# A change to a kernel

A Trainium2 kernel in Tile for eight cores. Each change is traced through the code before it is run; then its result is given, and at the end why.

## The inputs

From the reference program:

~~~python
kernel_name = 'mk_xattn_ffn_d2_seqx_r8_2cc2ec'
~~~

The reference program's inputs, by name, type and shape, before any split over the cores:

~~~text
x: bfloat16 [8, 256, 128]
ctx_768: bfloat16 [8, 256, 96]
L0_xattn_Wq: bfloat16 [128, 1024]
L0_xattn_Wk: bfloat16 [96, 1024]
L0_xattn_Wv: bfloat16 [96, 1024]
L0_xattn_Wo: bfloat16 [1024, 128]
L0_xattn_bo: bfloat16 [128]
L0_ffn_Wg: bfloat16 [8, 128]
L0_ffn_W1: bfloat16 [8, 512, 128]
L0_ffn_b1: bfloat16 [8, 512]
L0_ffn_Wo: bfloat16 [128, 256]
L0_ffn_bo: bfloat16 [128]
L1_xattn_q_w: bfloat16 [128, 128]
L1_xattn_q_b: bfloat16 [128]
L1_xattn_k_w: bfloat16 [96, 128]
L1_xattn_k_b: bfloat16 [128]
L1_xattn_v_w: bfloat16 [96, 128]
L1_xattn_v_b: bfloat16 [128]
L1_xattn_ln_g: bfloat16 [128]
L1_xattn_ln_b: bfloat16 [128]
L1_xattn_tln_g: bfloat16 [96]
L1_xattn_tln_b: bfloat16 [96]
L1_ffn_clip_x: bfloat16 [1]
L1_ffn_clip_down: bfloat16 [1]
L1_ffn_w_gate: bfloat16 [352, 128]
L1_ffn_w_up: bfloat16 [352, 128]
L1_ffn_w_down: bfloat16 [128, 352]
~~~

## The kernel

This version passes the check below.

~~~python
import math
import concourse.bass as bass
import concourse.tile as tile
from concourse import mybir
FP = mybir.dt.float32
BF = mybir.dt.bfloat16
HF = mybir.dt.float16
FR = mybir.dt.float32r
I8 = mybir.dt.int8
ALU = mybir.AluOpType
AF = mybir.ActivationFunctionType
AX = mybir.AxisListType
GROUPS = [list(range(8))]
MAGIC = 12582912.0
BIG = 3.0e38
PE_NS = 0.53
FFN_PREP = 31000.0
class Schedule:
    CROSS = 190
    SIZE = {FP: 4, FR: 4, BF: 2, HF: 2, I8: 1}
    def __init__(self, nc):
        self.eng = {"V": nc.vector, "S": nc.scalar, "G": nc.gpsimd, "T": nc.tensor}
        self.ops = []
        self.hist = {}
        self.heat = None
        self.floor = 0.0
        self.cols = {}
    def box(self, ap):
        sz = self.SIZE[ap.dtype]
        (ps, pn), free = ap.ap[0], ap.ap[1:]
        p0, c0 = divmod(int(ap.offset), ps) if ps else (0, int(ap.offset))
        n = 1 + sum((k - 1) * abs(st) for st, k in free)
        return ap.tensor.name, p0, p0 + pn, c0 * sz, (c0 + n) * sz
    def add(self, engines, costs, emit, writes, reads, ready=0.0, join=False):
        i = len(self.ops) - join
        deps = self.ops[i][3] if join else {}
        wide = engines == "T"
        for aps, wr in ((reads, False), (writes, True)):
            for ap in aps:
                name, p0, p1, c0, c1 = self.box(ap)
                if wide and wr:
                    p0, p1, c0, c1 = 0, 128, 0, 1 << 30
                live = self.hist.setdefault(name, [])
                for j, jw, q0, q1, d0, d1 in live:
                    if j != i and (wr or jw) and p0 < q1 and q0 < p1 and c0 < d1 and d0 < c1:
                        deps[j] = deps.get(j, False) or (jw and not wr) or (jw and wr)
        for aps, wr in ((reads, False), (writes, True)):
            for ap in aps:
                name, p0, p1, c0, c1 = self.box(ap)
                live = self.hist[name]
                if wr:
                    live[:] = [h for h in live if h[0] == i or not (p0 <= h[2] and h[3] <= p1 and c0 <= h[4] and h[5] <= c1)]
                live.append((i, wr, p0, p1, c0, c1))
        if join:
            e, c, first = self.ops[i][:3]
            def both(x):
                first(x)
                emit(x)
            self.ops[i] = (e, {k: c[k] + costs[k] for k in c}, both, deps, ready)
        else:
            self.ops.append((engines, costs, emit, deps, max(ready, self.floor)))
        return i
    def loaded(self, ap, t):
        self.add("D", {"D": 0.0}, None, [ap], [], ready=t)
    def issue(self):
        n = len(self.ops)
        succ = [[] for _ in range(n)]
        indeg = [0] * n
        for i, op in enumerate(self.ops):
            for j in op[3]:
                succ[j].append(i)
                indeg[i] += 1
        prio = [0.0] * n
        for i in reversed(range(n)):
            engines, costs = self.ops[i][:2]
            prio[i] = min(costs.values()) + max((prio[k] + 120 for k in succ[i]), default=0.0)
        free = {e: 0.0 for e in "VSGTD"}
        end, on = [0.0] * n, [None] * n
        ready = {i for i in range(n) if not indeg[i]}
        order = []
        def start(i, e):
            t = max(free[e], self.ops[i][4])
            for j, raw in self.ops[i][3].items():
                if on[j] != e:
                    lat = 0 if on[j] == "D" else self.CROSS
                else:
                    lat = 127 if raw and e in "VGS" else 0
                t = max(t, end[j] + lat)
            return t
        while ready:
            best = None
            for i in ready:
                for e in self.ops[i][0]:
                    t = start(i, e)
                    key = (t, -prio[i])
                    if best is None or key < best[0]:
                        best = (key, i, e)
            (t, _), i, e = best
            for k in ready:
                if e in self.ops[k][0] and k != i and prio[k] > prio[i] + 1:
                    tk = start(k, e)
                    if tk < t + 0.35 * self.ops[i][1][e]:
                        i, t = k, tk
            on[i] = e
            end[i] = free[e] = t + self.ops[i][1][e]
            order.append((t, i))
            ready.remove(i)
            for k in succ[i]:
                indeg[k] -= 1
                if not indeg[k]:
                    ready.add(k)
        last, owed = 0.0, 0.0
        for t, i in order:
            if on[i] == "T" and self.heat is not None:
                fill, begin, rate = self.heat
                if t > begin and last > begin:
                    owed += rate * (t - last)
                    m = max(0, min(math.ceil(owed / 128), int(0.85 * (t - last) / (128 * PE_NS))))
                    owed -= 128 * m
                    for _ in range(m):
                        fill()
                last = end[i]
                owed = max(-300.0, owed + rate * (end[i] - t) - self.cols[i])
            if self.ops[i][2] is not None:
                self.ops[i][2](on[i])
        self.ops, self.hist = [], {}
        return max(end)
class Recorder:
    WRITES = ("out", "accum_out")
    def __init__(self, sched, e):
        self.sched, self.e, self.open = sched, e, None
    def __getattr__(self, method):
        def call(*args, **kw):
            writes = [kw[k] for k in self.WRITES if kw.get(k) is not None]
            rest = list(args)
            if "out" not in kw:
                writes.append(rest.pop(0))
            reads = [a for a in rest + [v for k, v in kw.items() if k not in self.WRITES] if isinstance(a, bass.AP)]
            if method == "matmul" and not kw["start"]:
                reads.append(writes[0])
            cost = cost_ns(self.e, method, writes[0], reads, kw)
            def emit(e):
                getattr(self.sched.eng[e], method)(*args, **kw)
            join = False
            if method == "matmul":
                join = not kw["start"] and self.open == (len(self.sched.ops), self.sched.box(writes[0]))
            i = self.sched.add(self.e, {self.e: cost}, emit, writes, reads, join=join)
            if self.e == "T":
                k = (kw["lhsT"] if method == "matmul" else kw["in_"]).shape[0]
                self.sched.cols[i] = self.sched.cols.get(i, 0.0) + int(math.prod(writes[0].shape[1:])) * k / 128
            if method == "matmul":
                self.open = None if kw["stop"] else (len(self.sched.ops), self.sched.box(writes[0]))
        return call
def cost_ns(e, method, out, reads, kw):
    n = max(int(math.prod(out.shape[1:])), max((int(math.prod(r.shape[1:])) for r in reads), default=1) if e != "T" else 1)
    psum = any("PSUM" in str(r.space) for r in reads)
    two = out.dtype in (BF, HF) and all(r.dtype in (BF, HF) for r in reads if int(math.prod(r.shape[1:])) > 1)
    if e == "T":
        lhsT = kw["lhsT"] if method == "matmul" else kw["in_"]
        rhs = kw["rhs"] if method == "matmul" else kw["identity"]
        cols = int(math.prod(rhs.shape[1:]))
        weights = int(math.prod(lhsT.shape[1:]))
        c = (cols * (4 if lhsT.dtype is FP else 1) + (weights if lhsT.dtype in (FR, FP) else 0)) * PE_NS
        return c * (0.5 if lhsT.shape[0] <= 64 and cols >= 100 else 1)
    if e == "S":
        return (52 if psum else 93) + 0.834 * n + (94 if kw.get("accum_out") is not None or isinstance(kw.get("bias"), bass.AP) else 0)
    if e == "V":
        if method == "memset":
            return 10 + 0.25 * n
        aps = sum(isinstance(kw.get(k), bass.AP) for k in ("scalar1", "scalar2"))
        rate = 0.52 if (two or not psum) and method in ("tensor_copy", "tensor_scalar") else 1.04
        return 64 + rate * n + 60 * (aps == 2) + (50 if psum and n <= 8 else 0)
    if method == "memset":
        return 30 + 0.85 * n
    if kw.get("op") is ALU.pow:
        return 350 + 160 * n
    if method == "tensor_tensor":
        return 57 + 1.9 * n
    if method == "tensor_scalar":
        return 110 + 1.2 * n
    return 110 + 0.85 * n
def input_shard_spec():
    b = ("core_a", "core_b", "hbm")
    return {
        "x": (b, None, None),
        "ctx_768": (b, None, None),
        "L0_ffn_W1": (b, None, None),
        "L0_ffn_b1": (b, None),
    }
def kernel(tc, ins, outs):
    nc = tc.nc
    out = outs[0]
    with (
        tc.manual_schedule(),
        tc.tile_pool(name="const", bufs=1) as cp,
        tc.tile_pool(name="psum", bufs=1, space=bass.MemoryType.PSUM) as psp,
    ):
        uid = [0]
        def sb(shape, dt):
            uid[0] += 1
            return cp.tile(shape, dt, name=f"t{uid[0]}", tag=f"t{uid[0]}")
        sched = Schedule(nc)
        V, S, G, T = (Recorder(sched, e) for e in "VSGT")
        bank = {n: psp.tile([128, w], FP, name=n, tag=n) for n, w in (("S0", 1024), ("S1", 1024), ("O0", 512), ("O1", 512), ("M0", 512), ("M1", 512))}
        turn = {}
        def view(t, shape, dt=FP):
            if dt is not FP:
                t = t.bitcast(dt)
            t = t[0 : shape[0], 0 : int(math.prod(shape[1:]))]
            if len(shape) == 3:
                t = t.rearrange("p (a b) -> p a b", b=shape[2])
            elif len(shape) == 4:
                t = t.rearrange("p (a b c) -> p a b c", b=shape[2], c=shape[3])
            elif len(shape) == 5:
                t = t.rearrange("p (a b c d) -> p a b c d", b=shape[2], c=shape[3], d=shape[4])
            return t
        def rotate(key, n):
            turn[key] = turn.get(key, -1) + 1
            return turn[key] % n
        def psS(shape, dt=FP):
            return view(bank[f"S{rotate('S', 2)}"], shape, dt)
        def psO(shape, dt=FP):
            return view(bank[f"O{rotate('O', 2)}"], shape, dt)
        def psM(shape):
            return view(bank[f"M{rotate('M', 2)}"], shape)
        def misc(shape, dt=FP, cls="a"):
            i = {"a": lambda: rotate("a", 2), "b0": lambda: 2, "b1": lambda: 3}[cls]()
            return view(bank[f"M{i // 2}"][:, 256 * (i % 2) : 256 * (i % 2) + 256], shape, dt)
        rot = {}
        def ring(name, shape, dt, n=3):
            if name not in rot:
                rot[name] = [sb(shape, dt) for _ in range(n)]
            return rot[name][rotate("ring" + name, n)]
        x_sb = sb([128, 2, 128], BF)
        c_sb = sb([128, 2, 96], BF)
        wq = sb([128, 1024], BF)
        wk = sb([96, 1024], BF)
        wv = sb([96, 1024], BF)
        wo = sb([128, 8, 128], BF)
        w1s = sb([128, 4, 128], BF)
        b1s = sb([128, 4], BF)
        rows = sb([8, 128], BF)
        wgn = sb([8, 128], BF)
        won = sb([128, 256], BF)
        q_w = sb([128, 128], BF)
        k_w = sb([96, 128], BF)
        v_w = sb([96, 128], BF)
        wgu = sb([128, 6, 128], BF)
        wdn = sb([128, 352], BF)
        bo0 = sb([128, 128], BF)
        bo1 = sb([128, 128], BF)
        vbb = sb([128, 128], BF)
        clips = sb([128, 2], BF)
        sy, sc = nc.sync, nc.scalar
        def bcast_row(t, name):
            sy.dma_start(out=t[:], in_=ins[name].rearrange("(o d) -> o d", o=1).to_broadcast([128, 128]))
        nc.vector.memset(rows[:], 0.0)
        sc.dma_start(out=c_sb[:], in_=ins["ctx_768"][0].rearrange("(p t) d -> p t d", t=2))
        sy.dma_start(out=x_sb[:], in_=ins["x"][0].rearrange("(p t) d -> p t d", t=2))
        sc.dma_start(out=wk[:], in_=ins["L0_xattn_Wk"][:, :])
        sy.dma_start(out=wq[:], in_=ins["L0_xattn_Wq"][:, :])
        sc.dma_start(out=wv[:], in_=ins["L0_xattn_Wv"][:, :])
        sy.dma_start(out=w1s[:], in_=ins["L0_ffn_W1"][0].rearrange("(p c) d -> p c d", c=4))
        sy.dma_start(out=b1s[:], in_=ins["L0_ffn_b1"][0].rearrange("(p c) -> p c", c=4))
        sy.dma_start(out=wo[:], in_=ins["L0_xattn_Wo"].rearrange("(c p) d -> p c d", p=128))
        bcast_row(bo0, "L0_xattn_bo")
        sy.dma_start(out=wgn[:], in_=ins["L0_ffn_Wg"][:, :])
        sy.dma_start(out=k_w[:], in_=ins["L1_xattn_k_w"][:, :])
        sy.dma_start(out=v_w[:], in_=ins["L1_xattn_v_w"][:, :])
        for i, n in enumerate(["q_b", "k_b", "v_b", "ln_g", "ln_b", "tln_g", "tln_b"]):
            a = ins["L1_xattn_" + n]
            if n != "v_b":
                sy.dma_start(out=rows[i : i + 1, 0 : a.shape[0]], in_=a.rearrange("(o d) -> o d", o=1))
        sy.dma_start(out=won[:], in_=ins["L0_ffn_Wo"][:, :])
        bcast_row(bo1, "L0_ffn_bo")
        sy.dma_start(out=q_w[:], in_=ins["L1_xattn_q_w"][:, :])
        bcast_row(vbb, "L1_xattn_v_b")
        for j, n in enumerate(["w_gate", "w_up"]):
            a = ins["L1_ffn_" + n]
            sy.dma_start(out=wgu[:, 3 * j : 3 * j + 2, :], in_=a[0:256, :].rearrange("(c p) d -> p c d", p=128))
            sy.dma_start(out=wgu[0:96, 3 * j + 2, :], in_=a[256:352, :])
        sy.dma_start(out=wdn[:], in_=ins["L1_ffn_w_down"][:, :])
        for j, n in enumerate(["clip_x", "clip_down"]):
            sy.dma_start(out=clips[:, j : j + 1], in_=ins["L1_ffn_" + n].rearrange("(o d) -> o d", o=1).to_broadcast([128, 1]))
        for tile_, t in ((x_sb, 2200), (c_sb, 2800), (wk, 4200), (wq, 3600), (wv, 5200), (w1s, 4900), (b1s, 5000), (wo, 8800), (bo0, 9200), (wgn, 9200), (k_w, 9600), (v_w, 9900), (rows, 12000), (won, 12300), (bo1, 12500), (q_w, 12700), (vbb, 12900), (wgu, 14600), (wdn, 15000), (clips, 15500)):
            sched.loaded(tile_[:], t)
        idf = sb([128, 128], FP)
        idb = sb([128, 128], BF)
        idh = sb([128, 128], HF)
        idr = sb([128, 128], FR)
        G.memset(idf[:], 1.0)
        G.affine_select(out=idf[:], in_=idf[:], pattern=[[-1, 128]], compare_op=ALU.is_equal, fill=0.0, base=0, channel_multiplier=1)
        m4 = sb([128, 1], FP)
        V.memset(m4[:], -4.0)
        warm = sb([128, 1], FP)
        S.activation(out=warm[:], in_=m4[:], func=AF.Exp)
        mhalf = sb([128, 2], FP)
        V.memset(mhalf[:], -0.5)
        ones_row = sb([1, 128], FP)
        V.memset(ones_row[:], 1.0)
        xn1 = sb([128, 2, 128], HF)
        V.memset(xn1[:, :, 127:128], 1.0)
        v65 = sb([128, 2, 16, 65], HF)
        V.memset(v65[:, :, :, 64:65], 1.0)
        v9 = sb([128, 2, 16, 9], HF)
        V.memset(v9[:, :, :, 8:9], 1.0)
        m2p = sb([128, 2, 8], FP)
        V.memset(m2p[:], BIG)
        mk = sb([128, 4, 4], FP)
        mask = sb([128, 4], FP)
        G.memset(mk[:], 1.0)
        G.affine_select(out=mk[:], in_=mk[:], pattern=[[-8, 4], [-32, 4]], compare_op=ALU.is_ge, fill=0.0, base=0, channel_multiplier=1)
        G.affine_select(out=mk[:], in_=mk[:], pattern=[[8, 4], [32, 4]], compare_op=ALU.is_ge, fill=0.0, base=7, channel_multiplier=-1)
        V.tensor_copy(out=idb[:], in_=idf[:])
        V.tensor_copy(out=idh[:], in_=idf[:])
        V.tensor_copy(out=idr[:], in_=idf[:])
        def ln_stats(src, D, ts=(0, 1), twice=False):
            n = len(ts)
            st = sb([128, n, 6], FP)
            mv = sb([128, n, 2], FP)
            for i, t in enumerate(ts):
                V.bn_stats(out=st[:, i, :], in_=src[:, t, 0:D])
                V.bn_aggr(out=mv[:, i, :], in_=st[:, i, :])
            r = sb([128, n], FP)
            ve = sb([128, n], FP)
            a, b = (1.00001, 1e-10) if twice else (1.0, 1e-5)
            V.tensor_scalar(out=ve[:], in0=mv[:, :, 1], scalar1=a, scalar2=b, op0=ALU.mult, op1=ALU.add)
            G.tensor_tensor(out=r[:], in0=ve[:], in1=mhalf[:, 0:n], op=ALU.pow)
            return mv, r
        def ln_apply(dst, src, st, D, ts=(0, 1)):
            mv, r = st
            for i, t in enumerate(ts):
                V.tensor_scalar(out=dst[:, t, 0:D], in0=src[:, t, 0:D], scalar1=mv[:, i, 0:1], scalar2=r[:, i : i + 1], op0=ALU.subtract, op1=ALU.mult)
        keep = {}
        def copy(dst, src):
            costs = {"V": cost_ns("V", "tensor_copy", dst, [src], {}), "S": cost_ns("S", "copy", dst, [src], {})}
            sched.add("VS", costs, lambda e: nc.vector.tensor_copy(out=dst, in_=src) if e == "V" else nc.scalar.copy(out=dst, in_=src), [dst], [src])
        def product(dst, a, b):
            costs = {"V": cost_ns("V", "tensor_tensor", dst, [a, b], {}), "G": cost_ns("G", "tensor_tensor", dst, [a, b], {})}
            sched.add("VG", costs, lambda e: sched.eng[e].tensor_tensor(out=dst, in0=a, in1=b, op=ALU.mult), [dst], [a, b])
        def cast(dst, src):
            costs = {e: cost_ns(e, "tensor_copy", dst, [src], {}) for e in "VSG"}
            sched.add("VSG", costs, lambda e: nc.scalar.copy(out=dst, in_=src) if e == "S" else sched.eng[e].tensor_copy(out=dst, in_=src), [dst], [src])
        def scaled(dst, src, col):
            kw = {"scalar1": col}
            costs = {"V": 163.0, "S": 293.0, "G": 339.0}
            def emit(e):
                if e == "V":
                    nc.vector.tensor_scalar(out=dst, in0=src, scalar1=col, scalar2=None, op0=ALU.mult)
                elif e == "S":
                    nc.scalar.activation(out=dst, in_=src, func=AF.Copy, scale=col)
                else:
                    nc.gpsimd.tensor_scalar(out=dst, in0=src, scalar1=col, scalar2=1.0, op0=ALU.mult, op1=ALU.mult)
            sched.add("VSG", costs, emit, [dst], [src, col])
        def broadcast(dst, src, ns):
            box = {}
            def send(e):
                box["cm"] = tc.collective(replica_groups=GROUPS, shared_outs=[dst], sems=1)
                box["cc"] = box["cm"].__enter__()
                (box["sem"],) = box["cc"].sems
                box["cc"].remote_dma_broadcast_einops(dst, src, remote_sem=box["sem"], repeat="R p f -> S p R f")
            def wait(e):
                box["cc"].wait_inc(box["sem"], 16, acquire=[dst])
                box["cm"].__exit__(None, None, None)
            i = sched.add("G", {"G": 60.0}, send, [dst], [src])
            f = sched.add("D", {"D": ns}, None, [dst], [])
            sched.add("G", {"G": 60.0}, wait, [dst], [])
        cT = sb([96, 256], BF)
        xn = sb([128, 2, 128], HF)
        xnT = sb([128, 256], HF)
        qT = sb([128, 8, 256], HF)
        kT = sb([128, 8, 256], HF)
        def ctxT():
            ps = misc([128, 256], BF)
            for t in range(2):
                T.transpose(out=ps[0:96, t * 128 : t * 128 + 128], in_=c_sb[:, t, :], identity=idb[:])
            copy(cT[:], ps[0:96, :])
        def xT():
            ps = misc([128, 256], HF)
            for t in range(2):
                T.transpose(out=ps[:, t * 128 : t * 128 + 128], in_=xn[:, t, :], identity=idh[:])
            copy(xnT[:], ps[:])
        def evac(E, dst, src):
            copy(dst, src)
        def proj(ps, dst, w, src, c2, E):
            K = src.shape[0]
            for c in range(2):
                cc = 2 * c2 + c
                T.matmul(ps[:, c, :], lhsT=w[0:K, cc * 128 : cc * 128 + 128], rhs=src[0:K, :], start=True, stop=True)
            evac(E, dst[:, 2 * c2 : 2 * c2 + 2, :], ps[:])
        def q(i):
            proj(psM([128, 2, 256]), qT, wq, xnT, i, V)
        def k(i):
            proj(psO([128, 2, 256]), kT, wk, cT, i, S)
        def v(hf, jt, ps):
            T.matmul(ps, lhsT=cT[:, jt * 128 : jt * 128 + 128], rhs=wv[:, hf * 512 : hf * 512 + 512], start=True, stop=True)
            copy(v65[:, jt, 8 * hf : 8 * hf + 8, 0:64], ps.rearrange("p (h d) -> p h d", d=64))
        zero = sb([128, 512], BF)
        V.memset(zero[:], 0.0)
        def heat(n):
            ps = bank["S1"][:, 0:256]
            for i in range(n):
                sched.add("T", {"T": 216.0}, lambda e: nc.tensor.matmul(ps, lhsT=zero[:, 0:128], rhs=zero[:, 0:256], start=True, stop=True), [], [zero[:]])
        OT = sb([128, 8, 2, 128], FR)
        recs = sb([128, 2, 16], FP)
        def scores0(i):
            t, g = divmod(i, 4)
            Sp = psS([128, 2, 2, 2, 128])
            for c2 in range(2):
                for jt in range(2):
                    for hh in range(2):
                        T.matmul(Sp[:, hh, c2, jt, :], lhsT=kT[64 * hh : 64 * hh + 64, 2 * g + c2, jt * 128 : jt * 128 + 128], rhs=qT[64 * hh : 64 * hh + 64, 2 * g + c2, t * 128 : t * 128 + 128], start=True, stop=True)
            P = ring("P", [128, 2, 2, 2, 128], HF)
            S.activation(out=P[:], in_=Sp[:], func=AF.Exp, scale=0.125, bias=m4[:])
            keep["P", i] = P
        def pv0(i):
            t, g = divmod(i, 4)
            P = keep["P", i]
            O = psO([128, 4, 65])
            for h in range(4):
                for jt in range(2):
                    T.matmul(O[:, h, :], lhsT=P[:, h % 2, h // 2, jt, :], rhs=v65[:, jt, 4 * g + h, :], start=(jt == 0), stop=(jt == 1))
            rec = recs[:, t, 4 * g : 4 * g + 4]
            V.reciprocal(out=rec, in_=O[:, :, 64])
            On = ring("On", [128, 4, 64], FR, 4)
            V.tensor_tensor(out=On[:], in0=O[:, :, 0:64], in1=rec.unsqueeze(2).to_broadcast([128, 4, 64]), op=ALU.mult)
            keep["On", i] = On
        def tr0(i):
            t, g = divmod(i, 4)
            On = keep["On", i]
            ps = misc([128, 2, 128], FR)
            for c2 in range(2):
                T.transpose(out=ps[:, c2, :], in_=On[:, 2 * c2 : 2 * c2 + 2, :].rearrange("p h d -> p (h d)"), identity=idr[:])
            copy(OT[:, 2 * g : 2 * g + 2, t, :], ps[:])
        w1T = sb([128, 8, 512], HF)
        w1p = sb([128, 4, 128], HF)
        wgT = sb([128, 16], HF)
        woT = sb([128, 2, 128], BF)
        wor = sb([128, 8, 128], FR)
        xb = sb([128, 2, 128], FP)
        wgd = sb([8, 128], FP)
        wgh = sb([8, 2, 128], HF)
        def w1_prep():
            G.tensor_tensor(out=w1p[:, :, 0:127], in0=w1s[:, :, 0:127], in1=w1s[:, :, 127:128].to_broadcast([128, 4, 127]), op=ALU.subtract)
            G.tensor_copy(out=w1p[:, :, 127], in_=b1s[:])
        mine = sb([128, 2, 4, 64], HF)
        def w1_transpose():
            ps = misc([128, 4, 2, 64], HF)
            for c in range(4):
                T.transpose(out=ps[:, c, :, :].rearrange("p a b -> p (a b)"), in_=w1p[:, c, :], identity=idh[:])
            copy(mine[:].rearrange("p a c b -> p c a b"), ps[:])
        def w1_gather():
            broadcast(w1T[:], mine[:].rearrange("p a c b -> p (a c b)"), 5500.0)
            G.tensor_copy(out=wor[:], in_=wo[:])
            for t in range(2):
                G.tensor_tensor(out=xb[:, t, :], in0=x_sb[:, t, :], in1=bo0[:], op=ALU.add)
        def gate_weights_a():
            V.tensor_scalar(out=wgd[:], in0=wgn[:], scalar1=wgn[:, 127:128], scalar2=None, op0=ALU.subtract)
            V.tensor_copy(out=wgh[:, 0, :], in_=wgd[:])
            V.tensor_tensor(out=wgh[:, 1, :], in0=wgd[:], in1=wgh[:, 0, :], op=ALU.subtract)
        def gate_weights_b():
            ps = misc([128, 16], HF)
            for i in range(2):
                T.transpose(out=ps[:, 8 * i : 8 * i + 8], in_=wgh[:, i, :], identity=idh[0:8, 0:8])
            copy(wgT[:], ps[:])
        def wo_prep():
            wop = sb([128, 4, 64], BF)
            G.tensor_copy(out=wop[:], in_=won[:].rearrange("o (p c) -> o c p", c=4))
            wov = wop[:].rearrange("o c p -> o (c p)")
            ps = misc([128, 2, 128], BF)
            for i in range(2):
                T.transpose(out=ps[:, i, :], in_=wov[:, 128 * i : 128 * i + 128], identity=idb[:])
            copy(woT[:], ps[:])
        x1 = sb([128, 2, 128], FP)
        xn1T = sb([128, 2, 128], HF)
        comb = sb([128, 2, 8], FP)
        csum = sb([128, 2], FP)
        x1b = sb([128, 2, 128], FP)
        diag = sb([128, 2, 8, 128], HF)
        def out0(t):
            ps = misc([128, 128], cls=f"b{t}")
            for c in range(8):
                T.matmul(ps[:], lhsT=OT[:, c, t, :], rhs=wor[:, c, :], start=(c == 0), stop=(c == 7))
            V.tensor_tensor(out=x1[:, t, :], in0=ps[:], in1=xb[:, t, :], op=ALU.add)
            keep["ln1", t] = ln_stats(x1, 128, (t,))
        def norm1(t):
            ln_apply(xn1, x1, keep["ln1", t], 127, (t,))
            ps = misc([128, 128], HF, cls=f"b{t}")
            T.transpose(out=ps[:], in_=xn1[:, t, :], identity=idh[:])
            copy(xn1T[:, t, :], ps[:])
        def gate(t):
            lg = misc([128, 8], cls=f"b{t}")
            for i in range(2):
                T.matmul(lg[:], lhsT=xn1T[:, t, :], rhs=wgT[:, 8 * i : 8 * i + 8], start=(i == 0), stop=(i == 1))
            m8 = sb([128, 8], FP)
            lgs = sb([128, 8], FP)
            V.tensor_copy(out=lgs[:], in_=lg[:])
            V.max(out=m8[:], in_=lgs[:])
            nm = sb([128, 1], FP)
            V.tensor_scalar(out=nm[:], in0=m8[:, 0:1], scalar1=-1.0, scalar2=None, op0=ALU.mult)
            V.tensor_copy(out=m2p[:, t, 0:2], in_=m8[:, 0:2])
            ex = sb([128, 8], FP)
            sm = sb([128, 1], FP)
            S.activation(out=ex[:], in_=lgs[:], func=AF.Exp, bias=nm[:], accum_out=sm[:])
            mr = sb([128, 8], FP)
            V.match_replace(out=mr[:], in_to_replace=m2p[:, t, :], in_values=lgs[:], imm_value=BIG)
            keep["gate", t] = ex, sm, mr
        def gate2(t):
            ex, sm, mr = keep["gate", t]
            exs = sb([128, 8], FP)
            e01 = sb([128, 1], FP)
            V.scalar_tensor_tensor(out=exs[:], in0=mr[:], scalar=BIG, in1=ex[:], op0=ALU.is_equal, op1=ALU.mult)
            V.tensor_reduce(out=e01[:], in_=exs[:], axis=AX.X, op=ALU.add)
            den = sb([128, 1], FP)
            V.scalar_tensor_tensor(out=den[:], in0=sm[:], scalar=1e-9, in1=e01[:], op0=ALU.mult, op1=ALU.add)
            V.reciprocal(out=den[:], in_=den[:])
            V.tensor_scalar(out=comb[:, t, :], in0=exs[:], scalar1=den[:], scalar2=0.5, op0=ALU.mult, op1=ALU.mult)
            for e in range(0, 8, 4):
                G.affine_select(out=diag[:, t, e : e + 4, :], in_=comb[:, t, e : e + 4].unsqueeze(2).to_broadcast([128, 4, 128]), pattern=[[0, 4], [-1, 128]], compare_op=ALU.is_equal, fill=0.0, base=0, channel_multiplier=1)
            G.tensor_tensor(out=csum[:, t : t + 1], in0=e01[:], in1=den[:], op=ALU.mult)
            b1w = sb([128, 128], FP)
            G.tensor_scalar(out=b1w[:], in0=bo1[:], scalar1=csum[:, t : t + 1], scalar2=1.0, op0=ALU.mult, op1=ALU.mult)
            G.tensor_tensor(out=x1b[:, t, :], in0=b1w[:], in1=x1[:, t, :], op=ALU.add)
        gg_ = sb([128, 2, 8, 256], HF)
        def expert(t, e2):
            hp = psS([128, 2, 512])
            for ee in range(2):
                T.matmul(hp[:, ee, :], lhsT=xn1T[:, t, :], rhs=w1T[:, 2 * e2 + ee, :], start=True, stop=True)
            th = ring("th", [128, 2, 256], HF)
            S.activation(out=th[:], in_=hp[:, :, 256:512], func=AF.Tanh, scale=0.5)
            V.scalar_tensor_tensor(out=gg_[:, t, 2 * e2 : 2 * e2 + 2, :], in0=th[:], scalar=1.0, in1=hp[:, :, 0:256], op0=ALU.add, op1=ALU.mult)
        GT = sb([128, 2, 2, 128], HF)
        x2 = sb([128, 2, 128], FP)
        def comb_acc(t, e2):
            if e2 == 0:
                keep["acc", t] = [psO([128, 128]) for c in range(2)]
            for e in (2 * e2, 2 * e2 + 1):
                for c in range(2):
                    T.matmul(keep["acc", t][c][:], lhsT=gg_[:, t, e, c * 128 : c * 128 + 128], rhs=diag[:, t, e, :], start=(e == 0), stop=(e == 7))
        def out_moe(t):
            for c in range(2):
                copy(GT[:, t, c, :], keep["acc", t][c])
            ps = misc([128, 128], cls=f"b{t}")
            for c in range(2):
                T.matmul(ps[:], lhsT=GT[:, t, c, :], rhs=woT[:, c, :], start=(c == 0), stop=(c == 1))
            V.tensor_tensor(out=x2[:, t, :], in0=ps[:], in1=x1b[:, t, :], op=ALU.add)
            keep["ln2", t] = ln_stats(x2, 128, (t,), True)
        cols = sb([128, 8], FP)
        qwr = sb([128, 128], FR)
        kTm = sb([128, 4, 256], FR)
        zc = sb([128, 2, 96], FP)
        zcT = sb([96, 256], FP)
        kwf = sb([96, 128], FP)
        vwf = sb([96, 128], FP)
        def context_a():
            G.tensor_copy(out=kwf[:], in_=k_w[:])
            G.tensor_copy(out=vwf[:], in_=v_w[:])
            V.tensor_reduce(out=mask[:], in_=mk[:], axis=AX.X, op=ALU.max)
            ps = misc([128, 8], BF)
            T.transpose(out=ps[:], in_=rows[:], identity=idb[0:8, 0:8])
            V.tensor_copy(out=cols[:], in_=ps[:])
            ps = misc([128, 256])
            for t in range(2):
                T.transpose(out=ps[0:96, t * 128 : t * 128 + 128], in_=zc[:, t, :], identity=idf[:])
            S.activation(out=zcT[:], in_=ps[0:96, :], func=AF.Identity, scale=cols[0:96, 5:6], bias=cols[0:96, 6:7])
        def context_k():
            ps = misc([128, 256])
            T.matmul(ps[:], lhsT=kwf[:], rhs=zcT[:], start=True, stop=True)
            k1T = sb([128, 256], FP)
            S.activation(out=k1T[:], in_=ps[:], func=AF.Identity, bias=cols[:, 1:2])
            keep["k1T"] = k1T
        def context_mask():
            k1T = keep["k1T"]
            for m in range(4):
                G.tensor_scalar(out=kTm[:, m, :], in0=k1T[:], scalar1=mask[:, m : m + 1], scalar2=1.0, op0=ALU.mult, op1=ALU.mult)
            G.tensor_copy(out=qwr[:], in_=q_w[:])
        def context_v():
            ps = misc([128, 2, 128])
            for jt in range(2):
                T.matmul(ps[:, jt, :], lhsT=zcT[:, jt * 128 : jt * 128 + 128], rhs=vwf[:], start=True, stop=True)
            for jt in range(2):
                copy(v9[:, jt, :, 0:8], ps[:, jt, :].rearrange("p (h d) -> p h d", d=8))
        q1T = sb([128, 2, 128], FR)
        x2b = sb([128, 2, 128], FP)
        x3 = sb([128, 2, 128], FP)
        z2 = sb([128, 2, 128], FP)
        z2T = sb([128, 2, 128], FR)
        def query1(t):
            ln_apply(z2, x2, keep["ln2", t], 128, (t,))
            ps = misc([128, 128], cls=f"b{t}")
            T.transpose(out=ps[:], in_=z2[:, t, :], identity=idf[:])
            V.tensor_scalar(out=z2T[:, t, :], in0=ps[:], scalar1=cols[:, 3:4], scalar2=cols[:, 4:5], op0=ALU.mult, op1=ALU.add)
            G.tensor_tensor(out=x2b[:, t, :], in0=x2[:, t, :], in1=vbb[:], op=ALU.add)
        def query1b(t):
            ps = misc([128, 128], cls=f"b{t}")
            T.matmul(ps[:], lhsT=qwr[:], rhs=z2T[:, t, :], start=True, stop=True)
            V.tensor_scalar(out=q1T[:, t, :], in0=ps[:], scalar1=cols[:, 0:1], scalar2=None, op0=ALU.add)
        def scores1(i):
            t, gp, mp = i // 4, i // 2 % 2, i % 2
            Sp = psS([128, 2, 2, 2, 128])
            for mm in range(2):
                for jt in range(2):
                    for gg in range(2):
                        p0 = 32 * (2 * gp + gg)
                        T.matmul(Sp[:, gg, mm, jt, :], lhsT=kTm[p0 : p0 + 32, 2 * mp + mm, jt * 128 : jt * 128 + 128], rhs=q1T[p0 : p0 + 32, t, :], start=True, stop=True, tile_position=(p0, 0))
            P = ring("P1", [128, 2, 2, 2, 128], BF)
            S.activation(out=P[:], in_=Sp[:], func=AF.Exp, scale=float(1.0 / 8.0**0.5))
            keep["P1", i] = P
        def pv1(i):
            t, gp, mp = i // 4, i // 2 % 2, i % 2
            if i % 4 == 0:
                keep["O1", t] = psO([128, 16, 16])
            O1, P = keep["O1", t], keep["P1", i]
            for gg in range(2):
                for mm in range(2):
                    h = 4 * (2 * gp + gg) + 2 * mp + mm
                    for jt in range(2):
                        T.matmul(O1[:, h, 0:9], lhsT=P[:, gg, mm, jt, :], rhs=v9[:, jt, h, :], start=(jt == 0), stop=(jt == 1))
        z3 = sb([128, 2, 129], FP)
        z3T = sb([128, 2, 128], FP)
        az = sb([128, 2], FP)
        def out1(t):
            O1 = keep["O1", t]
            rec = sb([128, 16], FP)
            V.reciprocal(out=rec[:], in_=O1[:, :, 8])
            at = sb([128, 16, 8], FP)
            V.tensor_tensor(out=at[:], in0=O1[:, :, 0:8], in1=rec[:].unsqueeze(2).to_broadcast([128, 16, 8]), op=ALU.mult)
            V.tensor_tensor(out=x3[:, t, :], in0=at[:].rearrange("p h d -> p (h d)"), in1=x2b[:, t, :], op=ALU.add)
            keep["ln3", t] = ln_stats(x3, 128, (t,))
        def norm3(t):
            ln_apply(z3, x3, keep["ln3", t], 128, (t,))
            V.tensor_reduce(out=az[:, 0:1] if t else z3[:, 1, 128:129], in_=z3[:, t, 0 : 128 + t], axis=AX.X, op=ALU.max, apply_absolute_value=True)
            ps = misc([128, 128], cls=f"b{t}")
            T.transpose(out=ps[:], in_=z3[:, t, 0:128], identity=idf[:])
            copy(z3T[:, t, :], ps[:])
        wsc = sb([128, 7], FP)
        winv = sb([128, 7], FP)
        wguT = sb([128, 6, 128], BF)
        wdT = sb([128, 3, 128], BF)
        sgc = sb([128, 2], FP)
        wr = sb([128, 6, 128], FP)
        wint = sb([128, 6, 128], BF)
        wdr = sb([128, 384], FP)
        wdi = sb([128, 384], BF)
        def ffn_a():
            am = sb([128, 7], FP)
            V.memset(am[:], 1.0)
            for j in range(2):
                V.tensor_reduce(out=am[:, 3 * j : 3 * j + 2], in_=wgu[:, 3 * j : 3 * j + 2, :], axis=AX.X, op=ALU.max, apply_absolute_value=True)
                V.tensor_reduce(out=am[0:96, 3 * j + 2 : 3 * j + 3], in_=wgu[0:96, 3 * j + 2, :], axis=AX.X, op=ALU.max, apply_absolute_value=True)
            V.tensor_reduce(out=am[:, 6:7], in_=wdn[:], axis=AX.X, op=ALU.max, apply_absolute_value=True)
            V.tensor_scalar(out=wsc[:], in0=am[:], scalar1=1.0 / 127.0, scalar2=None, op0=ALU.mult)
            V.reciprocal(out=winv[:], in_=wsc[:])
            V.memset(wint[96:128, 2, :], 0.0)
            V.memset(wint[96:128, 5, :], 0.0)
            V.memset(wdi[:, 352:384], 0.0)
        def ffn_b(j):
            for c in range(3 * j, 3 * j + 3):
                n = 96 if c % 3 == 2 else 128
                G.tensor_scalar(out=wr[0:n, c, :], in0=wgu[0:n, c, :], scalar1=winv[0:n, c : c + 1], scalar2=MAGIC, op0=ALU.mult, op1=ALU.add)
                G.tensor_scalar(out=wint[0:n, c, :], in0=wr[0:n, c, :], scalar1=-MAGIC, scalar2=1.0, op0=ALU.add, op1=ALU.mult)
        def ffn_c():
            G.tensor_scalar(out=wdr[:, 0:352], in0=wdn[:], scalar1=winv[:, 6:7], scalar2=MAGIC, op0=ALU.mult, op1=ALU.add)
            G.tensor_scalar(out=wdi[:, 0:352], in0=wdr[:, 0:352], scalar1=-MAGIC, scalar2=wsc[:, 6:7], op0=ALU.add, op1=ALU.mult)
        def ffn_d():
            for j in range(2):
                ps = misc([128, 3, 128], BF)
                for c in range(3):
                    T.transpose(out=ps[:, c, :], in_=wint[:, 3 * j + c, :], identity=idb[:])
                copy(wguT[:, 3 * j : 3 * j + 3, :], ps[:])
        def ffn_e():
            ps = misc([128, 3, 128], BF)
            for c in range(3):
                T.transpose(out=ps[:, c, :], in_=wdi[:, c * 128 : c * 128 + 128], identity=idb[:])
            copy(wdT[:], ps[:])
            S.activation(out=sgc[:], in_=clips[:], func=AF.Tanh, scale=0.5)
            V.tensor_scalar(out=sgc[:], in0=sgc[:], scalar1=0.5, scalar2=0.5, op0=ALU.mult, op1=ALU.add)
            V.tensor_scalar(out=sgc[:], in0=sgc[:], scalar1=1.0 / 127.0, scalar2=None, op0=ALU.mult)
        def global_scale(a, n, col):
            ps = psO([1, n, 128])
            for i in range(n):
                T.transpose(out=ps[:, i, :], in_=a[:, i : i + 1], identity=idf[:])
            loc = sb([1, 1], FP)
            V.tensor_reduce(out=loc[:], in_=ps[:], axis=AX.XY, op=ALU.max)
            every = sb([1, 8, 1], FP)
            broadcast(every[:], loc[:], 1500.0)
            ps = misc([128, 8])
            T.matmul(ps[:], lhsT=ones_row[:], rhs=every[:].rearrange("p r f -> p (r f)"), start=True, stop=True)
            m = sb([128, 1], FP)
            V.tensor_reduce(out=m[:], in_=ps[:], axis=AX.X, op=ALU.max)
            sc = sb([128, 2], FP)
            V.tensor_scalar(out=sc[:, 0:1], in0=m[:], scalar1=sgc[:, col : col + 1], scalar2=None, op0=ALU.mult)
            V.reciprocal(out=sc[:, 1:2], in_=sc[:, 0:1])
            return sc
        heat(16)
        stx = ln_stats(x_sb, 128)
        ctxT()
        stc = ln_stats(c_sb, 96)
        ln_apply(xn, x_sb, stx, 128)
        k(0)
        k(1)
        xT()
        q(0)
        for jt in range(2):
            v(0, jt, bank[f"S{jt}"][:, 0:512])
        scores0(0)
        q(1)
        k(2)
        scores0(1)
        w1_prep()
        k(3)
        ln_apply(zc, c_sb, stc, 96)
        q(2)
        v(1, 0, psM([128, 512]))
        pv0(0)
        q(3)
        v(1, 1, psM([128, 512]))
        w1_transpose()
        w1_gather()
        scores0(2)
        pv0(1)
        tr0(0)
        scores0(3)
        pv0(2)
        tr0(1)
        gate_weights_a()
        scores0(4)
        pv0(3)
        tr0(2)
        gate_weights_b()
        scores0(5)
        pv0(4)
        tr0(3)
        context_a()
        scores0(6)
        out0(0)
        pv0(5)
        tr0(4)
        context_k()
        scores0(7)
        norm1(0)
        pv0(6)
        tr0(5)
        context_v()
        gate(0)
        expert(0, 0)
        pv0(7)
        tr0(6)
        gate2(0)
        expert(0, 1)
        tr0(7)
        expert(0, 2)
        out0(1)
        comb_acc(0, 0)
        expert(0, 3)
        comb_acc(0, 1)
        comb_acc(0, 2)
        norm1(1)
        comb_acc(0, 3)
        gate(1)
        wo_prep()
        expert(1, 0)
        gate2(1)
        out_moe(0)
        context_mask()
        expert(1, 1)
        query1(0)
        expert(1, 2)
        comb_acc(1, 0)
        query1b(0)
        comb_acc(1, 1)
        expert(1, 3)
        scores1(0)
        comb_acc(1, 2)
        scores1(1)
        comb_acc(1, 3)
        out_moe(1)
        pv1(0)
        sched.floor = FFN_PREP
        ffn_a()
        sched.floor = 0.0
        sched.floor = FFN_PREP
        ffn_b(0)
        sched.floor = 0.0
        scores1(2)
        pv1(1)
        query1(1)
        query1b(1)
        sched.floor = FFN_PREP
        ffn_b(1)
        sched.floor = 0.0
        scores1(3)
        pv1(2)
        sched.floor = FFN_PREP
        ffn_c()
        sched.floor = 0.0
        scores1(4)
        pv1(3)
        out1(0)
        scores1(5)
        pv1(4)
        norm3(0)
        sched.floor = FFN_PREP
        ffn_d()
        sched.floor = 0.0
        scores1(6)
        pv1(5)
        sched.floor = FFN_PREP
        ffn_e()
        sched.floor = 0.0
        scores1(7)
        pv1(6)
        pv1(7)
        out1(1)
        norm3(1)
        sx = global_scale(az, 1, 0)
        qi = sb([128, 256], I8)
        V.tensor_scalar(out=qi[:], in0=z3T[:].rearrange("p t i -> p (t i)"), scalar1=sx[:, 1:2], scalar2=None, op0=ALU.mult)
        xqT = sb([128, 256], BF)
        V.tensor_copy(out=xqT[:], in_=qi[:])
        sgh = sb([128, 3], FP)
        cu = sb([128, 3], FP)
        V.tensor_scalar(out=sgh[:], in0=wsc[:, 0:3], scalar1=sx[:, 0:1], scalar2=0.5, op0=ALU.mult, op1=ALU.mult)
        V.scalar_tensor_tensor(out=cu[:], in0=wsc[:, 3:6], scalar=sx[:, 0:1], in1=sgh[:], op0=ALU.mult, op1=ALU.mult)
        pg = psS([128, 4, 256])
        pu = psS([128, 4, 256])
        for c in range(3):
            T.matmul(pg[:, c, :], lhsT=wguT[:, c, :], rhs=xqT[:], start=True, stop=True)
        for c in range(3):
            T.matmul(pu[:, c, :], lhsT=wguT[:, 3 + c, :], rhs=xqT[:], start=True, stop=True)
        hT = sb([128, 3, 257], FP)
        th = sb([128, 3, 256], FP)
        up = sb([128, 3, 256], FP)
        ah = sb([128, 1], FP)
        V.memset(hT[:, 0, 256:257], 0.0)
        for i, c in enumerate((2, 0, 1)):
            n = 96 if c == 2 else 128
            S.activation(out=th[0:n, c, :], in_=pg[0:n, c, :], func=AF.Tanh, scale=sgh[0:n, c : c + 1])
            S.activation(out=up[0:n, c, :], in_=pu[0:n, c, :], func=AF.Copy, scale=cu[0:n, c : c + 1])
            V.scalar_tensor_tensor(out=th[0:n, c, :], in0=th[0:n, c, :], scalar=1.0, in1=pg[0:n, c, :], op0=ALU.add, op1=ALU.mult)
            product(hT[0:n, c, 0:256], th[0:n, c, :], up[0:n, c, :])
            V.tensor_reduce(out=(hT[0:n, 0, 256:257], hT[0:n, 1, 256:257], ah[:])[i], in_=hT[0:n, c, 0 : 256 + (i > 0)], axis=AX.X, op=ALU.max, apply_absolute_value=True)
        sh = global_scale(ah, 1, 1)
        hi = sb([128, 3, 256], I8)
        hq = sb([128, 3, 256], BF)
        for c in range(3):
            n = 96 if c == 2 else 128
            V.tensor_scalar(out=hi[0:n, c, :], in0=hT[0:n, c, 0:256], scalar1=sh[0:n, 1:2], scalar2=None, op0=ALU.mult)
            cast(hq[0:n, c, :], hi[0:n, c, :])
        x4 = sb([128, 2, 128], BF)
        ps = misc([128, 2, 128])
        for t in range(2):
            for c in range(3):
                n = 96 if c == 2 else 128
                T.matmul(ps[:, t, :], lhsT=hq[0:n, c, t * 128 : t * 128 + 128], rhs=wdT[0:n, c, :], start=(c == 0), stop=(c == 2))
        V.scalar_tensor_tensor(out=x4[:], in0=ps[:], scalar=sh[:, 0:1], in1=x3[:], op0=ALU.mult, op1=ALU.add)
        every = sb([128, 8, 256], BF)
        broadcast(every[:], x4[:].rearrange("p t d -> p (t d)"), 3000.0)
        sched.heat_ = (lambda: nc.tensor.matmul(bank["M1"][:, 128:256], lhsT=zero[:, 0:128], rhs=zero[:, 0:128], start=True, stop=True)), 10500.0, 1.05
        sched.issue()
        nc.sync.dma_start(out=out.rearrange("r (p t) d -> p r (t d)", t=2), in_=every[:])
~~~

## The check

Each version is built for the chip and then run in the instruction-level simulator with its race detector on. The run must end, and the outputs must be finite and agree with the reference within bounds. A version can fail by a data race, a semaphore race, a deadlock, NaN or inf, wrong values, a read of memory that it has not written, or a refusal by the build. The simulator fills memory that was never written with NaN and refuses most reads of bytes that still belong to an earlier tile. Tile gives a tile its slot at its first write; tiles of one tag take their slots in the order in which the code first writes them, while other ready work may be reordered; a deadlock over slots is found when the kernel is built.

## Change 1, to the kernel above

~~~diff
--- before.py
+++ after.py
@@ -7,6 +7,7 @@
 HF = mybir.dt.float16
 FR = mybir.dt.float32r
 I8 = mybir.dt.int8
+I32 = mybir.dt.int32
 ALU = mybir.AluOpType
 AF = mybir.ActivationFunctionType
 AX = mybir.AxisListType
@@ -14,16 +15,17 @@
 MAGIC = 12582912.0
 BIG = 3.0e38
 PE_NS = 0.53
-FFN_PREP = 31000.0
+FFN_PREP = 30000.0
 class Schedule:
     CROSS = 190
-    SIZE = {FP: 4, FR: 4, BF: 2, HF: 2, I8: 1}
+    SIZE = {I32: 4, FP: 4, FR: 4, BF: 2, HF: 2, I8: 1}
     def __init__(self, nc):
         self.eng = {"V": nc.vector, "S": nc.scalar, "G": nc.gpsimd, "T": nc.tensor}
         self.ops = []
         self.hist = {}
         self.heat = None
         self.floor = 0.0
+        self.glue = 0
         self.cols = {}
     def box(self, ap):
         sz = self.SIZE[ap.dtype]
@@ -142,7 +144,11 @@
             def emit(e):
                 getattr(self.sched.eng[e], method)(*args, **kw)
             join = False
-            if method == "matmul":
+            if self.sched.glue and self.e == "T":
+                join = self.sched.glue > 1
+                cost += 0 if join else 220.0
+                self.sched.glue = 2
+            elif method == "matmul":
                 join = not kw["start"] and self.open == (len(self.sched.ops), self.sched.box(writes[0]))
             i = self.sched.add(self.e, {self.e: cost}, emit, writes, reads, join=join)
             if self.e == "T":
@@ -406,10 +412,12 @@
         def scores0(i):
             t, g = divmod(i, 4)
             Sp = psS([128, 2, 2, 2, 128])
+            sched.glue = 1
             for c2 in range(2):
                 for jt in range(2):
                     for hh in range(2):
                         T.matmul(Sp[:, hh, c2, jt, :], lhsT=kT[64 * hh : 64 * hh + 64, 2 * g + c2, jt * 128 : jt * 128 + 128], rhs=qT[64 * hh : 64 * hh + 64, 2 * g + c2, t * 128 : t * 128 + 128], start=True, stop=True)
+            sched.glue = 0
             P = ring("P", [128, 2, 2, 2, 128], HF)
             S.activation(out=P[:], in_=Sp[:], func=AF.Exp, scale=0.125, bias=m4[:])
             keep["P", i] = P
@@ -598,11 +606,13 @@
         def scores1(i):
             t, gp, mp = i // 4, i // 2 % 2, i % 2
             Sp = psS([128, 2, 2, 2, 128])
+            sched.glue = 1
             for mm in range(2):
                 for jt in range(2):
                     for gg in range(2):
                         p0 = 32 * (2 * gp + gg)
                         T.matmul(Sp[:, gg, mm, jt, :], lhsT=kTm[p0 : p0 + 32, 2 * mp + mm, jt * 128 : jt * 128 + 128], rhs=q1T[p0 : p0 + 32, t, :], start=True, stop=True, tile_position=(p0, 0))
+            sched.glue = 0
             P = ring("P1", [128, 2, 2, 2, 128], BF)
             S.activation(out=P[:], in_=Sp[:], func=AF.Exp, scale=float(1.0 / 8.0**0.5))
             keep["P1", i] = P
@@ -616,15 +626,18 @@
                     h = 4 * (2 * gp + gg) + 2 * mp + mm
                     for jt in range(2):
                         T.matmul(O1[:, h, 0:9], lhsT=P[:, gg, mm, jt, :], rhs=v9[:, jt, h, :], start=(jt == 0), stop=(jt == 1))
+        recs1 = sb([128, 2, 16], FP)
         z3 = sb([128, 2, 129], FP)
         z3T = sb([128, 2, 128], FP)
         az = sb([128, 2], FP)
         def out1(t):
             O1 = keep["O1", t]
-            rec = sb([128, 16], FP)
-            V.reciprocal(out=rec[:], in_=O1[:, :, 8])
+            rec = recs1[:, t, :]
+            V.reciprocal(out=rec, in_=O1[:, :, 8])
             at = sb([128, 16, 8], FP)
-            V.tensor_tensor(out=at[:], in0=O1[:, :, 0:8], in1=rec[:].unsqueeze(2).to_broadcast([128, 16, 8]), op=ALU.mult)
+            V.tensor_tensor(out=at[:], in0=O1[:, :, 0:8], in1=rec.unsqueeze(2).to_broadcast([128, 16, 8]), op=ALU.mult)
+            add1(t, at)
+        def add1(t, at):
             V.tensor_tensor(out=x3[:, t, :], in0=at[:].rearrange("p h d -> p (h d)"), in1=x2b[:, t, :], op=ALU.add)
             keep["ln3", t] = ln_stats(x3, 128, (t,))
         def norm3(t):
@@ -633,6 +646,65 @@
             ps = misc([128, 128], cls=f"b{t}")
             T.transpose(out=ps[:], in_=z3[:, t, 0:128], identity=idf[:])
             copy(z3T[:, t, :], ps[:])
+        good = sb([128, 3], FP)
+        gsum = sb([1, 1], I32)
+        ones_col = sb([128, 1], FP)
+        def in_range(i, rec, lo, hi):
+            g = sb([128, 32], FP)
+            g = g[:, 0 : int(math.prod(rec.shape[1:]))]
+            V.tensor_scalar(out=g, in0=rec, scalar1=lo, scalar2=None, op0=ALU.is_ge)
+            V.scalar_tensor_tensor(out=g, in0=rec, scalar=hi, in1=g, op0=ALU.is_le, op1=ALU.mult)
+            V.tensor_reduce(out=good[:, i : i + 1], in_=g, axis=AX.X, op=ALU.add)
+        def guard_sum():
+            ps = misc([1, 3])
+            T.matmul(ps[:], lhsT=ones_col[:], rhs=good[:], start=True, stop=True)
+            V.tensor_reduce(out=gsum[:], in_=ps[:], axis=AX.X, op=ALU.add)
+        def attend(i, q_, k_, v_, scale, dt, idn, o, **pos):
+            Sp = psS([128, 256])
+            T.matmul(Sp[:], lhsT=q_, rhs=k_, start=True, stop=True, **pos)
+            m = ring("am", [128, 1], FP)
+            V.tensor_reduce(out=m[:], in_=Sp[:], axis=AX.X, op=ALU.max)
+            V.tensor_scalar(out=m[:], in0=m[:], scalar1=-scale, scalar2=None, op0=ALU.mult)
+            P = ring("aP" + str(dt), [128, 256], dt)
+            den = ring("aden", [128, 1], FP)
+            S.activation(out=P[:], in_=Sp[:], func=AF.Exp, scale=scale, bias=m[:], accum_out=den[:])
+            ps = misc([128, 2, 128], dt)
+            for jt in range(2):
+                T.transpose(out=ps[:, jt, :], in_=P[:, jt * 128 : jt * 128 + 128], identity=idn[:])
+            PT = ring("aPT" + str(dt), [128, 2, 128], dt)
+            V.tensor_copy(out=PT[:], in_=ps[:])
+            O = psO([128, int(math.prod(o.shape[1:]))])
+            for jt in range(2):
+                T.matmul(O[:], lhsT=PT[:, jt, :], rhs=v_[jt], start=(jt == 0), stop=(jt == 1))
+            V.reciprocal(out=den[:], in_=den[:])
+            V.tensor_scalar(out=o, in0=O[:], scalar1=den[:], scalar2=None, op0=ALU.mult)
+        def guarded():
+            for t in range(2):
+                ts = slice(t * 128, t * 128 + 128)
+                for c in range(8):
+                    On = ring("gOn", [128, 128], FR)
+                    for hh in range(2):
+                        p = slice(64 * hh, 64 * hh + 64)
+                        attend(c, qT[p, c, ts], kT[p, c, :], [v65[:, jt, 2 * c + hh, 0:64] for jt in range(2)], 0.125, HF, idh, On[:, p])
+                    ps = misc([128, 128], FR)
+                    T.transpose(out=ps[:], in_=On[:], identity=idr[:])
+                    V.tensor_copy(out=OT[:, c, t, :], in_=ps[:])
+                out0(t)
+                norm1(t)
+                gate(t)
+                gate2(t)
+                for e2 in range(4):
+                    expert(t, e2)
+                    comb_acc(t, e2)
+                out_moe(t)
+                query1(t)
+                query1b(t)
+                at = sb([128, 16, 8], FP)
+                for h in range(16):
+                    p = slice(32 * (h // 4), 32 * (h // 4) + 32)
+                    attend(h, q1T[p, t, :], kTm[p, h % 4, :], [v9[:, jt, h, 0:8] for jt in range(2)], float(1.0 / 8.0**0.5), BF, idb, at[:, h, :], tile_position=(p.start, 0))
+                add1(t, at)
+                norm3(t)
         wsc = sb([128, 7], FP)
         winv = sb([128, 7], FP)
         wguT = sb([128, 6, 128], BF)
@@ -776,9 +848,7 @@
         comb_acc(1, 3)
         out_moe(1)
         pv1(0)
-        sched.floor = FFN_PREP
         ffn_a()
-        sched.floor = 0.0
         sched.floor = FFN_PREP
         ffn_b(0)
         sched.floor = 0.0
@@ -812,7 +882,18 @@
         pv1(6)
         pv1(7)
         out1(1)
+        V.memset(ones_col[:], 1.0)
+        in_range(0, recs[:].rearrange("p t h -> p (t h)"), 1.6e-5, 64.0)
+        in_range(1, recs1[:, 0, :], 1e-33, 1e26)
+        in_range(2, recs1[:, 1, :], 1e-33, 1e26)
+        guard_sum()
         norm3(1)
+        sched.issue()
+        turn.clear()
+        ok = nc.values_load(gsum[0:1, 0:1], min_val=0, max_val=8192)
+        with tc.If(ok < 8192, preferred_fallthrough_block=False):
+            guarded()
+            sched.issue()
         sx = global_scale(az, 1, 0)
         qi = sb([128, 256], I8)
         V.tensor_scalar(out=qi[:], in0=z3T[:].rearrange("p t i -> p (t i)"), scalar1=sx[:, 1:2], scalar2=None, op0=ALU.mult)
~~~

### Trace

1. The diff, in order.
 - Adds `I32`, `SIZE[I32]=4`, `FFN_PREP` 30000, `self.glue`.
 - `Recorder`: while `glue` is set, tensor-engine calls after the first join one op.
 - `scores0` and `scores1` set `glue` around eight matmuls into S0 or S1.
 - `out1` writes reciprocals to `recs1[:, t, :]`; `add1` is split off.
 - New `good` [128,3], `gsum` [1,1] int32, `ones_col` [128,1]; functions `in_range`, `guard_sum` (M bank), `attend` (S, M and O banks, new rings), `guarded`.
 - `ffn_a` loses its floor.
 - After `out1(1)`: checks, a first `sched.issue()`, `turn.clear()`, `values_load`, and `tc.If` with `guarded()` and a second issue.

2. Glue. First matmul of `scores0(0)`: `glue` is 1, so `join = self.sched.glue > 1` is False, a new op at index n is added, and `glue` becomes 2. Second: join True, `i = len(self.ops) - 1` = n, the op just added. Eighth: the same, as nothing is recorded between them. Can a joined matmul depend on an op after n? No: `j != i` excludes n itself and every other recorded op has a lower index. `both` emits in recorded order. The graph stays acyclic.

3. Does glue leak? `sched.glue = 0` precedes `S.activation`, and `stop=True` leaves `self.open` None. The floor lost through `ready` on a join is 0.0 at these calls. Row tiles in `scores1` still differ only by `gg`; `gg` steps 512 fp32, so the two row tiles write two different 2 KiB banks. For matmuls of different row tiles, the PSUM page of the Trainium skill names a collision where they write one bank and quadrant. This closes.

4. `recs1`. `V.reciprocal(out=rec, in_=O1[:, :, 8])` writes [128,16] at t=0 and t=1, into disjoint halves. `unsqueeze(2)` on that slice has the form `pv0` uses. Sixteen values per t are read, and sixteen are written. `add1` follows with the same operands as before.

5. Guard inputs. `recs` is written by `pv0(i)` for i=0..7: t=i//4, columns 4g..4g+3, hence all 32 columns. `in_range` with i=0 flattens to 32; i=1 and 2 take 16 each. Each writes g over exactly the width read, then `good[:, i:i+1]`, so columns 0, 1 and 2 are complete. `V.memset(ones_col[:], 1.0)` is recorded before `guard_sum`. The matmul is lhsT [128,1], rhs [128,3], both fp32, output [1,3] in one M bank, start and stop set. `psum` read by the vector engine is legal.

6. The count: 32+16+16 = 64 per partition, times 128 = 8192, equal to `max_val=8192` and to the threshold. For moderate scores a denominator is about 256·e^-4 = 4.7, reciprocal 0.21, inside 1.6e-5 to 64. The second attention's sum near 256 gives 0.004, inside 1e-33 to 1e26. The small integer sums are exact in fp32. The branch would then be skipped; larger scores take it, so its contents are also checked.

7. `V.tensor_reduce(out=gsum[:], ..., op=ALU.add)` writes int32 from fp32 PSUM. Is that a low-precision accumulation? The destination is a 4-byte type in SBUF, and the summands are three integers of at most 4096. The Vector page of the Trainium skill gives fp32 internal compute, exact for integers below 2^24. Whether a builder check objects to an integer output is not shown; this remains a small residual risk.

8. The boundary. `issue()` emits everything recorded and resets `ops` and `hist`. Is an order lost for later ops? The list scheduler's history only chooses emission order; all earlier instructions are emitted first, and Tile tracks the tile accesses and generates the semaphores. `cols` keeps stale entries, but `issue()` reads them only when `heat` is not None, and the code assigns `heat_`, so `heat` stays None.

9. `turn.clear()` resets bank and ring turns. A ring then restarts at slot 0, possibly one whose last use was recent. The tiles are the same objects, so the tracked write-after-read waits apply. `keep` entries used after the clear are rewritten in `guarded` before use, or not used.

10. `attend`, trip c=0, hh=0: lhsT `qT[0:64, 0, ts]` [64,128], rhs `kT[0:64, 0, :]` [64,256], S0. hh=1: partitions 64..127, S1. The banks differ, and S0 is next rewritten only after its activation read. P is HF [128,256]; two transposes into 256 HF slots of an M view; PT; two accumulating matmuls into O0 or O1, one group open at a time. `On[:, p]` takes 64 columns; both halves are written before the transpose with `idr`, all float32r. Last trip c=7 is the same.

11. Second attention, h=0, 7, 15: p is 0..31, 32..63, 96..127; kTm index 0, 3, 3; tile position matches p.start. h=3 uses S1 and h=4 uses S0. h=4 rewrites S0 after h=2's readers, which themselves follow h=2's matmul. h=5 in S1 follows h=3's activation. No two row tiles share an open bank. `at[:, h, :]` is filled for all 16 h before `add1`.

12. `guarded` middle part: `comb_acc(t, 0)` takes both O banks and no `psO` falls between it and `out_moe`. Constants it needs, `wor`, `wgT`, `w1T`, `woT`, `kTm`, `qwr`, column 127 of `xn1` and the BIG columns of `m2p`, were written by earlier ops and are not overwritten. `norm3(0)` writes `z3[:, 1, 128:129]` before `norm3(1)` reads 129 columns into `az`. No collective lies inside, so cores taking different branches still meet the same broadcasts.

13. Space. All tiles have unique tags in a one-buffer pool; PSUM gains none. New SBUF: five rings of 3×512 B = 7680 B, plus two `at`, two `b1w` and small tiles, about 11 KiB. A tally of the older tiles gives roughly 150 KiB, far from the limit of about 208 KiB. No slot is shared across tags, so no slot cycle can form.

14. `ffn_a` without floor: `wgu`, `wdn` still carry load times, and `wint`, `wdi` partial writes are tracked by box. Only timing moves. A single global emission order that respects dependences keeps engine queues consistent.

15. `values_load` reads the int32 written through the vector engine; `gsum` is a Tile tile, so its write is tracked, and Tile owns the semaphores around an `If`. How `tc.If` behaves under `manual_schedule` is not printed; no printed line contradicts it.

16. Weighing: no certain fault was met. The riskiest new access is the register read of `gsum` with the branch behind it; it is closed by `guard_sum()` being emitted by `sched.issue()` before `values_load`, with an exact total of 8192. The remaining risk is a build check on the integer reduction or the branch. The forecast is a pass.

Verdict before the run: it passes the check (chance of passing: 74 in 100).

### Result

The version was refused by the build.

~~~text
ValueError: Not accumulating in float32! This might be a precision bug. Fix or silence `with nc.allow_low_precision(reason=...):`
~~~

## Trying a fix

The build refuses an add reduction whose destination is not float32, unless `nc.allow_low_precision` encloses it. In `guard_sum`, change 1 writes `V.tensor_reduce(out=gsum[:], in_=ps[:], axis=AX.X, op=ALU.add)`, and `gsum` is `sb([1, 1], I32)`. Step 7 raised this question and left it as a risk. The values fit: three column sums total at most 8192, far below 2^24, but the check goes by type. The message names no line; `gsum` is the only non-float32 output of an add reduction among the printed lines. The reduction in `in_range` writes float32 `good`, and `gate2` writes float32 `e01`. A repair that does not silence the check has to sum in float32 and still give `values_load` an int32. A float32 tile followed by a converting copy does both without silencing the check.

~~~diff
--- before.py
+++ after.py
@@ -649,4 +649,5 @@
         good = sb([128, 3], FP)
         gsum = sb([1, 1], I32)
+        gsum_f = sb([1, 1], FP)
         ones_col = sb([128, 1], FP)
         def in_range(i, rec, lo, hi):
@@ -659,5 +660,6 @@
             ps = misc([1, 3])
             T.matmul(ps[:], lhsT=ones_col[:], rhs=good[:], start=True, stop=True)
-            V.tensor_reduce(out=gsum[:], in_=ps[:], axis=AX.X, op=ALU.add)
+            V.tensor_reduce(out=gsum_f[:], in_=ps[:], axis=AX.X, op=ALU.add)
+            V.tensor_copy(out=gsum[:], in_=gsum_f[:])
         def attend(i, q_, k_, v_, scale, dt, idn, o, **pos):
             Sp = psS([128, 256])
~~~

The reduction now accumulates in float32, and the copy converts an integer of at most 8192 exactly. `SIZE` knows `I32`, so the recorder accepts the copy, and both instructions are emitted before `values_load`. The new tile adds four bytes per partition of data. The first refusal may have hidden another in the register load, in the `tc.If` under manual scheduling, or in the branch body; these remain the main risk, and a pass is likelier than not. Chance of passing: 80 in 100.

The patched version passed the check.

The run confirms that the build accepts a float32 sum followed by a conversion; the patched version was not run on a chip. The patch cures the fault for the check, since the program now accumulates in float32. It gives up only one extra one-element vector copy and four bytes per partition of data, and no part of the change. The printed lines show no other place to mend. The pass does not show whether the branch was taken.

## Why change 1 failed

The rule comes from the message: a `tensor_reduce` with `ALU.add` must write float32 unless `nc.allow_low_precision` encloses it. Before the change nothing broke it, since the kernel's one add reduction, in `gate2`, wrote an FP tile and the other reductions were maxima. The recorder delays the new call, so the refusal comes when the first `sched.issue()` emits it. Only the checker objects here: the Vector page of the Trainium skill supports the exactness of so small an integer sum.

On a chip. The build refuses this version, so no program exists and nothing reaches a chip.

The trace in hindsight. Step 7 reached the exact line and asked the right question, "Is that a low-precision accumulation?". It then answered from numerical exactness and left the builder as "a small residual risk". The check counts a refusal by the build as a failure, and exactness does not bear on a check of the output's type. Step 16 repeated the discount.

Step 7's bound, "three integers of at most 4096", holds.

Step 15's doubt about how `tc.If` behaves under `manual_schedule` closes as far as the check goes: the patched version keeps `values_load` and the branch, and it passes.

To carry over. When a change adds a `tensor_reduce` with `ALU.add`, check the dtype of its output tile: an output that is not float32, such as the int32 here, is refused without `allow_low_precision`, even where every sum is exact.
